# A change to a kernel

A Trainium2 kernel in raw Bass. Each change is traced through the code before it is run; then its result is given, and at the end why.

## The inputs

The reference program's inputs, by name, type and shape:

~~~text
x: float32 [3125, 256]
src: int32 [50000]
dst: int32 [50000]
edge_type_8: int32 [50000]
edge_weight: float32 [50000]
L0_gnn_weight: float32 [256, 256]
L0_gnn_bias: float32 [256]
L1_gnn_weight: float32 [8, 256, 256]
L1_gnn_bias: float32 [256]
~~~

## The kernel

This version passes the check below. Parts that the changes do not touch are left out, as marked.

~~~python
import concourse.bass as bass
from concourse import mybir
from contextlib import ExitStack
def gnn_kernel(nc, x, src, dst, etype, ew, w0, b0, w1, b1, out):
    f32, i32 = mybir.dt.float32, mybir.dt.int32
    bf16, f16, f32r = mybir.dt.bfloat16, mybir.dt.float16, mybir.dt.float32r
    ALU = mybir.AluOpType
    ACT = mybir.ActivationFunctionType
    ds = bass.ds
    P = 128
    N, D = x.shape
    E = src.shape[0]
    R = w1.shape[0]
    KC = D // P
    NB = -(-N // P)
    NFULL = N // P
    NREST = N - NFULL * P
    NP = NB * P
    EP = 125
    EC = E // EP
    CH = 2
    CCS = (200, 200, 110, 135, 155)
    NS = len(CCS)
    CC = max(CCS)
    G = 5
    OFF = [sum(CCS[0 if s < CH else CH:s]) for s in range(NS)]
    TGS = [-(-EP * c // P) for c in CCS]
    TS = [tg + NB - 1 for tg in TGS]
    T, TG = max(TS), max(TGS)
    MS = [sum(TS[:s]) for s in range(NS + 1)]
    GS = [sum(TGS[:s]) for s in range(NS + 1)]
    FR = 4
    SR = FR * G
    LAG = 4
    AH = 5
    OR = 10
    RF = 4
    RING = 4
    RR = 32
    ENDING = 20
    assert EP * EC == E and sum(CCS[:CH]) == EC == sum(CCS[CH:])
    assert all(c % G == 0 and EP * c % P and tg % RF == 0 and t % LAG == 0 and P < t <= 2 * P and RR < tg < 256
               for c, tg, t in zip(CCS, TGS, TS))
    BEHIND = (0, 8, 3, 3, 3)
    def at_step(m, c):
        return c * (TS[m] - ENDING) // CCS[m + 1]
    def columns_at(m, t):
        return [c for c in range(CCS[m + 1]) if at_step(m, c) == t]
    def every(m):
        return 4 if TS[m] > 190 else 2
    def chain(m):
        return every(m) * NB
    def place_step(m, j):
        first, last = chain(m) + 24, TS[m] - ENDING + 2
        return first + j * (last - first) // (PAIRS - 1)
    TU = 5
    SG = 8
    HR = 2
    TAIL = 28
    G1 = R // 2
    CP = 125
    CQ = CCS[0] - CP
    FIRST = [b * 9 // 2 for b in range(NB)]
    MORE = 75
    assert CP % G == 0 and MORE % G == 0 and FIRST[-1] < CP and NB == TU * TU
    def last_apart(s):
        return s == NS - 1
    def begins(s, k):
        return EP * CCS[s] * k // (NB - 1 if last_apart(s) else NB)
    def ends(s, k):
        return TS[s] if k == NB - 1 else begins(s, k + 1) // P + k + 1
    ENDED = [ends(NS - 1, k) for k in range(NB)]
    READY = [ends(CH - 1, k) for k in range(NB)]
    NEED = [[t - min(k for k in range(NB) if t < ends(s, k)) for t in range(TS[s])] for s in range(NS)]
    assert all(0 <= b - a <= 1 for n in NEED for a, b in zip(n, n[1:])) and all(n[-1] == tg - 1 for n, tg in zip(NEED, TGS))
    RANK_UNIT = 32768
    Q = 32
    PARTS = ((0, RANK_UNIT), (Q, P), (2 * Q, 1))
    KP = 3 * Q
    OTHER = 2.0 ** 20
    PAIRS = (NB + 1) // 2
    HEAD = 18
    HELD = 20
    NSF = (5, 5, 2, 2, 2)
    EPS = 1e-5
    KEY_LOW = 16
    table0 = nc.dram_tensor("table0", [NP, D], f32, kind="Internal").ap()
    table1 = nc.dram_tensor("table1", [R * NP, D], f32, kind="Internal").ap()
    tables = (table0, table1)
    scattered = nc.dram_tensor("scattered", [P * T, 2], f32, kind="Internal").ap()
    back_rows = scattered.rearrange("(p t) k -> p (t k)", p=P)
    def col0(s):
        return CP + sum(CCS[1:s]) if s else 0
    ctx = ExitStack()
    with ctx:
        def sb(name, shape, dt=f32):
            return ctx.enter_context(nc.sbuf_tensor(name, shape, dt))
        at = {}
        def sb_under(name, shape, dt=f32):
            at[name] = -(-nc.sbuf_base // 32) * 32
            return sb(name, shape, dt)
        def sb_over(under, name, shape, dt, off=0):
            return nc.alloc_sbuf_tensor_at(name, shape, dt, offset=at[under] + off)
        def sem(name):
            return ctx.enter_context(nc.semaphore(name))
        iota_p = sb("iota_p", [P, P])
        iota_g16 = sb("iota_g16", [P, P, G], f16)
        iota_t16 = sb("iota_t16", [P, T], f16)
        iota_q16 = sb("iota_q16", [P, 4, Q], f16)
        tape = sb("tape", [EP, 4 * Q], bf16)
        rank_w = sb("rank_w", [EP, EP], bf16)
        ident_q = sb("ident_q", [NB, KP])
        sel = sb("sel", [KP, NB], bf16)
        sel_w = sb("sel_w", [KP, NB, EP], bf16)
        part = sb("part", [P, 1])
        ident = sb("ident", [P, P])
        ones = sb("ones", [P, P])
        zeros16 = sb("zeros16", [P, 2 * T], bf16)
        bias1 = sb("bias1", [P, D])
        x_sb = sb_under("x_sb", [P, NB, D])
        x1_sb = sb("x1_sb", [P, NB, D])
        agg1 = x_sb
        st_sum = sb("st_sum", [P, NB])
        st_sq = sb("st_sq", [P, NB])
        st_mean = sb("st_mean", [P, NB])
        st_std = sb("st_std", [P, NB])
        rstd = sb("rstd", [P, NB])
        shift = sb("shift", [P, NB])
        bn6 = sb("bn6", [P, NB, 6])
        mv = sb("mv", [P, NB, 2])
        eps_t = sb("eps_t", [P, 1])
        w1_hi = sb_under("w1_hi", [P, KC, R, D], f32r)
        w1_sb = sb_under("w1_sb", [P, KC, R, D])
        w1_lo = sb_over("w1_sb", "w1_lo", [P, KC, R, D], f32r)
        src_i, dst_i, type_i = (sb(f"edge_i{k}", [EP, EC], i32) for k in range(3))
        ew_part = [sb_under(f"ew_part{k}", [EP, EC]) for k in range(3)]
        bucket = sb("bucket", [EP, CC], f16)
        hi16 = [sb(f"hi16_{k}", [EP, CC], f16) for k in range(2)]
        lo16 = [sb(f"lo16_{k}", [EP, CC], f16) for k in range(2)]
        hi32, lo32 = ([sb_over(f"ew_part{k}", f"{n}32_{k}", [EP, CC], f32, off=j * CC * 4) for k in range(2)]
                      for j, n in enumerate(("hi", "lo")))
        pos_t = [sb(f"pos_t{k}", [EP, CC]) for k in range(2)]
        pos_p = [sb(f"pos_p{k}", [EP, CC], f16) for k in range(2)]
        tmp_i = sb("tmp_i", [EP, CC], i32)
        dec = [sb(f"dec{k}", [P, T]) for k in range(4)]
        scratch = [d[0:EP, 0:CC] for d in dec]
        in_column = sb("in_column", [KP, CC])
        ahead = sb("ahead", [KP, CC])
        first_i = sb("first_i", [KP, CC], i32)
        first16 = sb("first16", [KP, CC], bf16)
        pos_acc = sb("pos_acc", [EP, 2 * CC])
        mask = sb("mask", [EP, NB * CC], bf16)
        step_tile = dec[0][0:1, :]
        col_i = sb("col_i", [KP, 1], i32)
        col_f = sb("col_f", [KP, 1])
        col_first = sb("col_first", [KP, 1])
        col_end = sb("col_end", [KP, 1])
        ended = sb("ended", [NB, T])
        diag = sb("diag", [NB, KP])
        key_row = sb("key_row", [NB, KP])
        key_col = sb("key_col", [NB, 1])
        fewer = sb("fewer", [NB, KP])
        lie_before = sb("lie_before", [NB, KP])
        col_start = sb("col_start", [KP, 1])
        col_rank = sb("col_rank", [KP, 1])
        at_rank = sb("at_rank", [NB, NB])
        ready_off = sb("ready_off", [1, NB], i32)
        done_off = sb("done_off", [1, NB], i32)
        done_row = sb("done_row", [1, NB], i32)
        ready_row = sb("ready_row", [1, NB], i32)
        tile_off = [sb(f"tile_off{k}", [1, T], i32) for k in range(3)]
        order_row = sb("order_row", [NB, KP])
        order_col = sb("order_col", [NB, 1])
        begin_end = sb("begin_end", [NB, 2])
        begin_end_i = sb("begin_end_i", [NB, 2], i32)
        slot_off = [sb(f"slot_off{k}", [1, T], i32) for k in range(3)]
        tile_col = sb("tile_col", [P, 2])
        at_tile = [sb(f"at_tile{k}", [P, 2, TG]) for k in range(2)]
        idx_T = sb("idx_T", [P, 2, P])
        oh_t = sb("oh_t", [EP, SR, T], bf16)
        oh_p = sb("oh_p", [EP, FR, P, G], f16)
        oh_f = [sb(f"oh_f{k}", [EP, FR, P, G], f16) for k in range(2)]
        idx = [sb(f"idx{k}", [P, T], i32) for k in range(2)]
        local = [sb(f"local{k}", [P, T]) for k in range(2)]
        ew_s = [sb(f"ew_s{k}", [P, T]) for k in range(2)]
        rows0 = sb_under("rows", [P, RR, D])
        before = sb_over("rows", "before", [P, P], f32, off=HELD * D * 4)
        bias0 = sb_over("rows", "bias0", [P, D], f32, off=HELD * D * 4 + P * 4)
        past_bias = HELD * D * 4 + P * 4 + D * 4
        ew_f = sb_over("rows", "ew_f", [EP, EC], f32, off=past_bias)
        ew16 = [sb_over("rows", f"ew16_{k}", [EP, EC], bf16, off=past_bias + EC * 4 + k * EC * 2) for k in range(2)]
        assert past_bias + EC * 8 <= RR * D * 4
        w0_sb = sb_over("rows", "w0_sb", [P, KC, D], f32)
        h0 = sb_over("rows", "h0", [P, TU, D], f32, off=2 * D * 4)
        hT0 = sb_over("rows", "hT0", [P, TU, KC, P], f32, off=(2 + TU) * D * 4)
        stage0 = sb_over("rows", "stage0", [P, 2, D], f32, off=(2 + 2 * TU) * D * 4)
        rest0 = (4 + 2 * TU) * D * 4
        pay = sb_over("rows", "pay", [EP, CQ, 2], f32, off=rest0)
        place = sb_over("rows", "place", [EP, CQ], i32, off=rest0 + -(-CQ * 8 // 32) * 32)
        assert rest0 + -(-CQ * 8 // 32) * 32 + CQ * 4 <= HELD * D * 4
        back = sb_over("x_sb", "back", [P, T, 2], f32)
        assert T * 8 <= 2 * D * 4
        rows1 = sb_over("w1_hi", "rows1", [P, RR, D], f32)
        assert RR * D * 4 == 2 * KC * R * D * 4 and at["w1_sb"] == at["w1_hi"] + KC * R * D * 4
        done = rows0[:, 0:NB, :]
        oh_m = sb("oh_m", [P, OR, P])
        oh_f0 = [sb_over("w1_hi" if k < 3 else "w1_sb", f"oh_f0_{k}", [EP, FR, P, G], f16 if k < 2 else bf16,
                         off=k % 3 * FR * P * G * 2) for k in range(5)]
        oh_p0 = sb_over("w1_sb", "oh_p0", [EP, FR, P, G], f16, off=2 * FR * P * G * 2)
        assert 3 * FR * P * G * 2 <= KC * R * D * 4
        stage1 = sb_over("x_sb", "stage1", [P, SG, 2 * D], f32)
        h_ring = sb_over("x_sb", "h_ring", [P, HR, D], f32, off=SG * 2 * D * 4)
        hT_hi = sb_over("x_sb", "hT_hi", [P, HR, KC, P], f32r, off=(SG * 2 + HR) * D * 4)
        hT_lo = sb_over("x_sb", "hT_lo", [P, HR, KC, P], f32r, off=(SG * 2 + 2 * HR) * D * 4)
        assert (SG * 2 + 3 * HR) * D * 4 <= NB * D * 4
        bank = [ctx.enter_context(nc.psum_tensor(f"bank{i}", [P, 512], f32)) for i in range(8)]
        SB = (0, 1, 6)
        RANK = bank[7]
        def bank_h0(k):
            return bank[(5, 3)[k % 2]][:, 0:D].rearrange("p (k n) -> p k n", k=KC)
        def bank_t0(k):
            return bank[(4, 2)[k % 2]][:, 0:D]
        def ring_of(s):
            return (oh_p0, oh_f0) if s < CH else (oh_p, oh_f)
        def sorted_field(s, k):
            return bank[SB[k // 2]][:, k % 2 * TS[s]:(k % 2 + 1) * TS[s]]
        transposed = bank[1][:, 0:D].rearrange("p (k n) -> p k n", k=KC)
        def steps_of(s, h):
            return min(P, TS[s] - h * P)
        def index_steps(s, h):
            return bank[SB[0]][0:steps_of(s, h), h * P:(h + 1) * P]
        def index_tiles(s):
            return bank[SB[0]][:, 2 * P:2 * P + TGS[s]]
        def ring_rows(s):
            return rows1 if s >= CH else rows0
        def table_bank(q):
            return bank[4 + q % 3]
        def totals(s):
            return RANK[0:KP, 0:CCS[s]]
        def place_bank(s, j):
            return (bank[2] if s == 0 and j % 2 else RANK)[0:EP, :]
        def column(k):
            return RANK[0:KP, 320 + k:321 + k]
        def message_bank(m, t):
            pair = t // 2 + (MS[m] - MS[CH] if m >= CH else 0) // 2
            return bank[2 + pair % (2 if m == 1 else 4)][:, t % 2 * D:(t % 2 + 1) * D]
        def message_ring(m, t):
            return RING if m == 1 or m == CH and t < RING else 2 * RING
        s_const = sem("s_const")
        s_ident = sem("s_ident")
        s_zero = sem("s_zero")
        s_zeroed = sem("s_zeroed")
        s_pay = sem("s_pay")
        s_scat = sem("s_scat")
        s_back = sem("s_back")
        s_dst = sem("s_dst")
        s_edges = sem("s_edges")
        s_x = sem("s_x")
        s_w = sem("s_w")
        s_bias = sem("s_bias")
        s_dve = sem("s_dve")
        s_mask = sem("s_mask")
        s_first = sem("s_first")
        s_places = sem("s_places")
        s_min = sem("s_min")
        s_diag = sem("s_diag")
        s_keyrow = sem("s_keyrow")
        s_selected = sem("s_selected")
        s_selw = sem("s_selw")
        s_headstats = sem("s_headstats")
        s_bn = sem("s_bn")
        s_total = sem("s_total")
        s_fewer = sem("s_fewer")
        s_ordered = sem("s_ordered")
        s_ended = sem("s_ended")
        s_tilerow = sem("s_tilerow")
        s_tileoff = sem("s_tileoff")
        s_positions = sem("s_positions")
        s_x1 = sem("s_x1")
        s_agginit = sem("s_agginit")
        s_ohp = sem("s_ohp")
        s_ewpart = sem("s_ewpart")
        s_sortready = sem("s_sortready")
        s_fieldready = sem("s_fieldready")
        s_sortfree = sem("s_sortfree")
        s_sorted = sem("s_sorted")
        s_index = sem("s_index")
        s_decoded = sem("s_decoded")
        s_stats = [sem(f"s_stats{i}") for i in range(2)]
        s_std = [sem(f"s_std{i}") for i in range(2)]
        s_norm = [sem(f"s_norm{i}") for i in range(2)]
        s_h = [sem(f"s_h{i}") for i in range(2)]
        s_tp = [sem(f"s_tp{i}") for i in range(2)]
        s_hT = [sem(f"s_hT{i}") for i in range(2)]
        s_hlo = sem("s_hlo")
        s_whi = sem("s_whi")
        s_wlo = sem("s_wlo")
        s_mm = [sem(f"s_mm{i}") for i in range(2)]
        s_staged = sem("s_staged")
        s_stored0 = [sem(f"s_stored0_{k}") for k in range(2)]
        s_stored1 = [sem(f"s_stored1_{u}") for u in range(SG)]
        s_bankfree = sem("s_bankfree")
        s_agg = sem("s_agg")
        s_recip = sem("s_recip")
        s_idxstep = sem("s_idxstep")
        s_idxturned = sem("s_idxturned")
        s_idxT = sem("s_idxT")
        s_idxtile = sem("s_idxtile")
        s_rows = [sem(f"s_rows{u}") for u in range(RR)]
        s_ohm = sem("s_ohm")
        s_msg = sem("s_msg")
        s_acc = sem("s_acc")
        s_final = sem("s_final")
        s_out = sem("s_out")
        block = ctx.enter_context(nc.Block())
        @block.sync
        def _(sp):
            def edges(a):
                return a.rearrange("(p c) -> p c", p=EP)
            sp.dma_start(dst_i[:, :], edges(dst)).then_inc(s_dst, 16)
            sp.dma_start(src_i[:, :], edges(src)).then_inc(s_edges, 16)
            sp.dma_start(type_i[:, :], edges(etype)).then_inc(s_edges, 16)
            sp.dma_start(ew_f[:, :], edges(ew)).then_inc(s_edges, 16)
            sp.wait_ge(s_const, 2)
            sp.dma_start(x_sb[0:NREST, NFULL, :], x[NFULL * P:N, :]).then_inc(s_x, 16)
            sp.dma_start(x_sb[:, 0:NFULL, :],
                         x[0:NFULL * P, :].rearrange("(b p) d -> p b d", p=P)).then_inc(s_x, 16)
            sp.dma_start(w0_sb[:, :, :], w0.rearrange("(k p) d -> p k d", p=P)).then_inc(s_w, 16)
            sp.dma_start(bias0[:, :], b0.partition_broadcast(P)).then_inc(s_bias, 16)
            sp.dma_start(bias1[:, :], b1.partition_broadcast(P)).then_inc(s_bias, 16)
            sp.wait_ge(s_zero, 1)
            for k in range(2):
                sp.dma_start(back_rows[:, k * T:(k + 1) * T], zeros16[:, :].bitcast(f32)).then_inc(s_zeroed, 16)
            for b in range(NB):
                sp.wait_ge(s_staged, b + 1)
                sp.dma_start(table0[b * P:(b + 1) * P, :], stage0[:, b % 2, :]).then_inc(s_stored0[b % 2], 16)
            sp.wait_ge(s_sorted, CH)
            for k in range(KC):
                sp.dma_start(w1_sb[:, k, :, :],
                             w1[:, k * P:(k + 1) * P, :].rearrange("r p d -> p r d")).then_inc(s_w, 16)
            table1_rows = table1.rearrange("(r n) d -> n r d", r=R)
            sp.wait_ge(s_tileoff, CH)
            for k in range(NB):
                _, (row,) = nc.values_load_multi_w_load_instructions(
                    ready_row[0:1, k:k + 1], engines=[mybir.EngineType.SP], min_val=0, max_val=(NB - 1) * P,
                    skip_runtime_bounds_check_because="ready_row holds block numbers times P")
                for g in range(G1):
                    q = k * G1 + g
                    sp.wait_ge(s_bankfree, q + 1)
                    sp.dma_start(table1_rows[ds(row, P), 2 * g:2 * g + 2, :],
                                 stage1[:, q % SG, :].rearrange("p (r d) -> p r d", r=2)).then_inc(s_stored1[q % SG], 16)
            sp.wait_ge(s_tileoff, NS)
            for k in range(NB - 1):
                _, (row,) = nc.values_load_multi_w_load_instructions(
                    done_row[0:1, k:k + 1], engines=[mybir.EngineType.SP], min_val=0, max_val=(NB - 2) * P,
                    skip_runtime_bounds_check_because="done_row holds block numbers times P, the last block's last")
                sp.wait_ge(s_final, k + 1)
                sp.dma_start(out[ds(row, P), :], done[:, k, :]).then_inc(s_out, 16)
            sp.wait_ge(s_final, NB)
            sp.dma_start(out[NFULL * P:N, :], done[0:NREST, NB - 1, :]).then_inc(s_out, 16)
            sp.wait_ge(s_out, 16 * NB)
        @block.gpsimd
        def _(pool):
            allow = dict(allow_small_or_imprecise_dtypes=True)
            nc.gpsimd.iota(iota_p[:, :], pattern=[[1, P]], base=0, channel_multiplier=0, **allow)
            nc.gpsimd.iota(part[:, :], pattern=[[0, 1]], base=0, channel_multiplier=1, **allow)
            nc.gpsimd.iota(iota_q16[:, :, :], pattern=[[0, 4], [1, Q]], base=0, channel_multiplier=0, **allow)
            nc.gpsimd.iota(iota_t16[:, :], pattern=[[1, T]], base=0, channel_multiplier=0, **allow)
            nc.gpsimd.memset(zeros16[:, :], 0.0).then_inc(s_zero, 1)
            nc.gpsimd.memset(eps_t[:, :], EPS)
            nc.gpsimd.memset(ones[:, :], 1.0).then_inc(s_const, 1)
            nc.gpsimd.memset(x_sb[:, NFULL, :], 0.0).then_inc(s_const, 1)
            nc.gpsimd.iota(iota_g16[:, :, :], pattern=[[1, P], [0, G]], base=0, channel_multiplier=0,
                           **allow).then_inc(s_const, 1)
            pool.wait_ge(s_zeroed, 32)
            pool.wait_ge(s_pay, 1)
            pool.nop(nofuse=True)
            for c in range(CQ):
                pool.indirect_dma_start(
                    out=scattered[:, :], out_offset=bass.IndirectOffsetOnAxis(ap=place[:, c:c + 1], axis=0),
                    in_=pay[:, c, :], in_offset=None).then_inc(s_scat, 16)
            pool.wait_ge(s_scat, 16 * CQ)
            pool.wait_ge(s_h[0], 2)
            pool.wait_ge(s_x1, 2)
            pool.dma_start(back[:, :, :].rearrange("p t k -> p (t k)"), back_rows).then_inc(s_back, 16)
            for k in range(2):
                pool.wait_ge(s_stored0[k], (NB + 1 - k) // 2 * 16)
            def gathers(s, table):
                pool.wait_ge(s_index, s + 1)
                for t in range(TGS[s]):
                    g = GS[s] + t
                    if t % RF == 0:
                        before_t, m = t + RF - 1 - RR, s
                        if before_t < 0 and s not in (0, CH):
                            before_t, m = before_t + TGS[s - 1], s - 1
                        if before_t >= 0:
                            pool.wait_ge(s_msg, MS[m] + min(TS[m] - 1, before_t + NB - 1) + 1)
                        pool.nop(nofuse=True)
                    pool.indirect_dma_start(
                        out=ring_rows(s)[:, g % RR, :], out_offset=None, in_=table[:, :],
                        in_offset=bass.IndirectOffsetOnAxis(ap=idx[s % 2][:, t:t + 1], axis=0),
                    ).then_inc(s_rows[g % RR], 16)
            for s in range(CH):
                gathers(s, table0)
            for q in range(NB * G1 - SG, NB * G1):
                pool.wait_ge(s_stored1[q % SG], 16 * (q // SG + 1))
            for s in range(CH, NS):
                gathers(s, table1)
        @block.scalar
        def _(act):
            act.wait_ge(s_selected, 1)
            nc.scalar.activation(sel_w[:, :, :], sel[:, :].rearrange("p (b e) -> p b e", e=1).broadcast_to([KP, NB, EP]),
                                 ACT.Copy).then_inc(s_selw, 1)
            act.wait_ge(s_x, 32)
            act.wait_ge(s_const, 2)
            def mean(b):
                nc.scalar.activation(x1_sb[:, ds(b, 1), :], x_sb[:, ds(b, 1), :], ACT.Identity, scale=-1.0 / D,
                                     accum_out=st_mean[:, ds(b, 1)]).then_inc(s_stats[0], 1)
            def deviation(b):
                nc.scalar.activation(x1_sb[:, ds(b, 1), :], x_sb[:, ds(b, 1), :], ACT.Square,
                                     bias=st_mean[:, ds(b, 1)],
                                     accum_out=st_sq[:, ds(b, 1)]).then_inc(s_stats[0], 1)
            mean(0)
            with act.Fori(1, HEAD) as b:
                mean(b)
            act.wait_ge(s_stats[0], HEAD)
            deviation(0)
            with act.Fori(1, HEAD) as b:
                deviation(b)
            act.wait_ge(s_stats[0], 2 * HEAD)
            act.wait_ge(s_headstats, 1)
            nc.scalar.activation(st_std[:, :], st_sq[:, :], ACT.Sqrt, bias=eps_t[:, 0:1],
                                 scale=1.0 / D).then_inc(s_std[0], 1)
            def scaled_fields(s, group, r, cols):
                act.wait_ge(s_ohp, group + (col0(s) // G + 1))
                if s == 0:
                    fields = ((4, ew_part[2]),) if cols >= MORE else ((3, ew_part[1]), (4, ew_part[2]))
                elif s < CH:
                    fields = ((2, ew_part[0]), (3, ew_part[1]), (4, ew_part[2]))
                else:
                    fields = ((0, hi32[s % 2]), (1, lo32[s % 2]))
                places, into = ring_of(s)
                for v in range(G):
                    for k, f in fields:
                        last = nc.scalar.activation(into[k][:, r, :, v], places[:, r, :, v], ACT.Copy,
                                                    scale=f[:, cols + v:cols + v + 1])
                    last.then_inc(s_fieldready, 1)
            act.wait_ge(s_norm[0], 1)
# ... lines 449 to 467 left out
            for c in range(FIRST[-1] + 25):
                if c < CP and c % G == 0:
                    scaled_fields(0, c // G, c // G % FR, c)
                table0_part(c)
            def sort_group(s, c):
                scaled_fields(s, c // G, c // G % FR, c + (OFF[s] if s < CH else 0))
            def phase(m):
                for c in range(0, CCS[m + 1], G):
                    sort_group(m + 1, c)
# ... lines 477 to 482 left out
            def table_part(t):
                for k in range(NB):
# ... lines 485 to 503 left out
                    for g in range(G1):
                        if t == READY[k] + 21 + 2 * g:
# ... lines 506 to 509 left out
                            nc.scalar.activation(stage1[:, q % SG, :], table_bank(q)[:, :],
                                                 ACT.Copy).then_inc(s_bankfree, 1)
            act.wait_ge(s_tileoff, CH)
            for t in range(TS[1] + TAIL):
# ... lines 514 to 524 left out
        def _(dve):
            steps = [0]
            def step(ins):
                steps[0] += 1
                ins.then_inc(s_dve, 1)
                dve.wait_ge(s_dve, steps[0])
            V = nc.vector
# ... lines 532 to 546 left out
            def chunk(a, s):
                return a[:, OFF[s]:OFF[s] + CCS[s]]
            def own(a, s):
                return a[:, 0:CCS[s]]
            def buckets(s):
                node = dst_i if s < CH else src_i
                step(V.tensor_scalar(own(tmp_i, s), chunk(node, s), 7, None, ALU.logical_shift_right))
                step(V.tensor_copy(own(bucket, s), own(tmp_i, s)))
# ... lines 555 to 571 left out
            def first_half(s):
                return pos_acc[:, 0:CCS[s]]
            def both_halves(s):
                return pos_acc[:, 0:2 * CCS[s]]
            def masks(s, b):
                V.tensor_scalar(mask[:, b * CCS[s]:(b + 1) * CCS[s]], own(bucket, s), iota_p[0:EP, b:b + 1], None,
                                ALU.is_equal).then_inc(s_mask, 1)
            def count_ahead(s, piece=None):
                if piece in (None, 0):
                    dve.wait_ge(s_total, s + 1)
                    step(V.tensor_copy(own(in_column, s), totals(s)))
                if piece in (None, 1):
                    step(V.tensor_tensor_scan(own(ahead, s), own(in_column, s), own(in_column, s), 0.0, ALU.add, ALU.max))
            def counts(s):
                return ahead[0:NB, CCS[s] - 1:CCS[s]]
# ... lines 587 to 600 left out
            def take_places(s, j):
                dve.wait_ge(s_places, j + (s * PAIRS + 1))
                dve.wait_ge(s_min, j + s * PAIRS)
                acc = first_half(s) if j == PAIRS - 1 else both_halves(s)
                V.tensor_tensor(acc, acc, place_bank(s, j)[:, 0:CCS[s] if j == PAIRS - 1 else 2 * CCS[s]],
                                ALU.min).then_inc(s_min, 1)
            def block_edges(s, piece=None):
                count_ahead(s, piece)
                if piece in (None, 2):
                    V.tensor_scalar(diag[:, :], ident_q[:, :], counts(s), None, ALU.mult).then_inc(s_diag, 1)
            def rank_chain(s, u):
                if 1 <= u <= 3:
                    block_edges(s, u - 1)
                if u == 5:
                    order_keys(s, 0)
                if u == 8:
                    order_keys(s, 1)
                if 12 <= u <= 17:
                    begin_blocks(s, u - 12)
                if u in (21, 22):
                    step_tiles(s, u - 21)
# ... lines 622 to 698 left out
            def over_places(a, c):
                return a[:, c:c + G].rearrange("p (m g) -> p m g", m=1).broadcast_to(group_of)
# ... lines 701 to 713 left out
            def sort_tile(s, c):
                V.tensor_scalar(oh_t[:, c % SR, 0:TS[s]], iota_t16[0:EP, 0:TS[s]], pos_t[s % 2][:, c:c + 1], None,
                                ALU.is_equal).then_inc(s_sortready, 1)
            def steps_wide(a, s):
                return a[:, 0:TS[s]]
# ... lines 719 to 732 left out
            def turn_index(s):
                dve.wait_ge(s_idxturned, s + 1)
                for h in range(2):
                    last = V.tensor_copy(idx_T[0:steps_of(s, h), h, :], index_steps(s, h))
                last.then_inc(s_idxT, 1)
            def tile_index(s):
                dve.wait_ge(s_idxtile, s + 1)
                V.tensor_copy(idx[s % 2][:, 0:TGS[s]], index_tiles(s)).then_inc(s_index, 1)
# ... lines 741 to 756 left out
            def one_hot(s, t):
                slot = (MS[s] + t) % OR
                if s < CH:
                    V.tensor_scalar(oh_m[:, slot, :], iota_p[:, :], local[s % 2][:, t:t + 1],
                                    ew_s[s % 2][:, t:t + 1], ALU.is_equal, ALU.mult).then_inc(s_ohm, 1)
                else:
                    V.tensor_scalar(oh_m[:, slot, :], iota_p[:, :], local[s % 2][:, t:t + 1], None,
                                    ALU.is_equal).then_inc(s_ohm, 1)
            def offsets(s, t):
                _, got = nc.values_load_multi_w_load_instructions(
                    tile_off[s % 3][0:1, t:t + LAG], engines=[mybir.EngineType.DVE], min_val=0,
                    max_val=(NB - 1) * D, skip_runtime_bounds_check_because="step_tiles() clamps them")
                return got
            def accumulate(s, off, t):
                acc = (x1_sb if s < CH else agg1)[:, :, :].rearrange("p b d -> p (b d)")
                dve.wait_ge(s_acc, MS[s] + t + 1)
                V.tensor_tensor(acc[:, ds(off, D)], acc[:, ds(off, D)], message_bank(s, t), ALU.add).then_inc(s_acc, 1)
            def steps_of_phase(m, side=None, summed=None, after=None):
                for t in range(TS[m]):
                    back = (m, t - LAG) if t >= LAG else (m - 1, TS[m - 1] - LAG + t) if m not in (0, CH) else None
                    if back and t % LAG == 0:
                        got = offsets(*back)
                    if back and t % 2 == 0:
                        dve.wait_ge(s_msg, MS[back[0]] + back[1] + 2)
                    if m + 1 < NS:
# ... lines 782 to 791 left out
                    if back:
                        accumulate(back[0], got[t % LAG], back[1])
                        if summed and back[0] == m:
                            summed(back[1] + 1)
                    if after:
                        after(t)
            def last_sums(m, summed=None):
                got = offsets(m, TS[m] - LAG)
                for u in range(LAG):
                    t = TS[m] - LAG + u
                    if u % 2 == 0:
                        dve.wait_ge(s_msg, MS[m] + t + 2)
                    accumulate(m, got[u], t)
                    if summed:
                        summed(t + 1)
            def rank_side(m, t):
                s, gap = m + 2, every(m)
                if t % gap == 1 and t // gap < NB:
                    masks(s, t // gap)
                if chain(m) <= t < chain(m) + 23:
                    rank_chain(s, t - chain(m))
                for j in range(PAIRS):
                    if t == place_step(m, j) + (3 if gap == 4 else 2):
                        take_places(s, j)
            def next_side(m, t):
                u = t - (TS[m] - ENDING)
                s = m + 1
                if u == BEHIND[s] + (3 if s < CH else 2):
                    decode_index(s)
                if u == (13 if s < CH else 9):
                    turn_index(s)
                if u == (14 if s < CH else 11):
                    decode_local(s)
                if u == (16 if s < CH else 13):
                    tile_index(s)
            def both_sides(m):
                def side(t):
                    if m + 2 < NS:
                        rank_side(m, t)
                    if m + 1 < NS:
                        next_side(m, t)
                return side
            def phase(m):
                if m + 2 < NS:
                    buckets(m + 2)
                steps_of_phase(m, side=both_sides(m))
                if m + 2 < NS:
                    keys(m + 2)
                    positions(m + 2)
# ... lines 841 to 879 left out
            def init_block(b):
                V.tensor_tensor(x1_sb[:, ds(b, 1), :], x_sb[:, ds(b, 1), :],
                                bias0[:, :].rearrange("p (b d) -> p b d", b=1), ALU.add).then_inc(s_x1, 1)
            def rank_part(c):
# ... lines 884 to 891 left out
                if c == 62:
                    step_tiles(1)
                if c >= 74 and (c - 74) % 4 == 0:
                    take_places(1, (c - 74) // 4)
            step_tiles(0)
# ... lines 897 to 972 left out
                        skip_runtime_bounds_check_because="done_off holds block numbers times D")
                    got, own = agg_flat[:, ds(off, D)], x1_flat[:, ds(off, D)]
                else:
                    got, own = agg1[:, k, :], x1_sb[:, k, :]
                V.scalar_tensor_tensor(done[:, k, :], got, 0.0, own, ALU.max, ALU.add).then_inc(s_final, 1)
            steps_of_phase(NS - 1, summed=output)
            last_sums(NS - 1, output)
        @block.tensor
        def _(pe):
            TE = nc.tensor
            pe.sem_inc(s_sortfree, SR)
            def count_block(s, b):
                if b == 0 and s:
                    pe.wait_ge(s_min, s * PAIRS)
                    pe.wait_ge(s_tileoff, s)
                pe.wait_ge(s_mask, s * NB + b + 1)
                last = TE.matmul(totals(s), tape[:, NB - 1 - b:NB - 1 - b + KP], mask[:, b * CCS[s]:(b + 1) * CCS[s]],
                                 start=(b == 0), stop=(b == NB - 1))
                if b == NB - 1:
                    last.then_inc(s_total, 1)
            def key_rows(s):
                pe.wait_ge(s_diag, s + 1)
                TE.matmul(RANK[0:NB, 208:208 + KP], ones[0:NB, 0:NB], diag[:, :], start=True,
                          stop=True).then_inc(s_keyrow, 1)
            def begin_blocks(s):
                pe.wait_ge(s_fewer, s + 1)
                kw = dict(start=True, stop=True)
                TE.matmul(column(0), lie_before[:, :], ones[0:NB, 0:1], **kw)
                TE.matmul(column(1), fewer[:, :], ones[0:NB, 0:1], **kw).then_inc(s_ordered, 1)
            def spread_places(s, j):
                bs = range(2 * j, min(2 * j + 2, NB))
                if j == 0:
                    pe.wait_ge(s_first, s + 1)
                    if s:
                        pe.wait_ge(s_tileoff, s + 1)
                    else:
                        pe.wait_ge(s_selw, 1)
                ahead_of = 2 if s == 0 else 1
                if j >= ahead_of:
                    pe.wait_ge(s_min, s * PAIRS + j + 1 - ahead_of)
                into, n_cols = place_bank(s, j), CCS[s]
                TE.matmul(into[:, 0:len(bs) * n_cols], rank_w[:, :], mask[:, bs[0] * n_cols:(bs[-1] + 1) * n_cols],
                          start=True, stop=False)
                for n, b in enumerate(bs):
                    last = TE.matmul(into[:, n * n_cols:(n + 1) * n_cols], sel_w[:, b, :], first16[:, 0:n_cols],
                                     start=False, stop=(n == len(bs) - 1))
                last.then_inc(s_places, 1)
            def step_tiles(s):
                pe.wait_ge(s_ended, s + 1)
                kw = dict(start=True, stop=True)
                TE.matmul(RANK[0:1, 0:TS[s]], part[0:NB, 0:1], ended[:, 0:TS[s]], **kw)
                TE.matmul(RANK[0:1, T:T + TS[s]], col_rank[0:NB, 0:1], ended[:, 0:TS[s]], **kw)
                for h in range(2):
                    n = steps_of(s, h)
                    TE.matmul(RANK[0:n, 2 * T + h:2 * T + h + 1], ended[:, h * P:h * P + n], col_rank[0:NB, 0:1], **kw)
                TE.matmul(RANK[0:1, 448:448 + NB], part[0:NB, 0:1], at_rank[:, :], **kw).then_inc(s_tilerow, 1)
            def turn_index(s):
                pe.wait_ge(s_idxstep, s + 1)
                steps = idx[s % 2][:, :].bitcast(f32)
                for h in range(2):
                    last = TE.transpose(index_steps(s, h), steps[:, h * P:h * P + steps_of(s, h)], ident[:, :])
                last.then_inc(s_idxturned, 1)
            def tile_index(s):
                pe.wait_ge(s_idxT, s + 1)
                for h in range(2):
                    n = steps_of(s, h)
                    last = TE.matmul(index_tiles(s), idx_T[0:n, h, :], at_tile[s % 2][0:n, h, 0:TGS[s]],
                                     start=(h == 0), stop=(h == 1))
                last.then_inc(s_idxtile, 1)
            def sort_edges(s, kind):
                for k in range(0, NSF[s], 2):
                    w = TS[s] * min(2, NSF[s] - k)
                    last = TE.matmul(bank[SB[k // 2]][:, 0:w], zeros16[0:EP, 0:P], zeros16[0:EP, 0:w],
                                     start=(kind == "open"), stop=(kind == "close"))
                if kind == "close":
                    last.then_inc(s_sorted, 1)
            def sort_column(s, c):
                pe.wait_ge(s_fieldready, c + (col0(s) + 1))
                pe.wait_ge(s_sortready, c + (col0(s) + 1))
                _, fields = ring_of(s)
                for k in range(NSF[s]):
                    last = TE.matmul(sorted_field(s, k), fields[k][:, c // G % FR, :, c % G], oh_t[:, c % SR, 0:TS[s]],
                                     start=False, stop=False)
                last.then_inc(s_sortfree, 1)
            rows_flat = [ring_rows(s)[:, :, :].rearrange("p r d -> p (r d)") for s in range(NS)]
            def slots(s, t):
                _, got = nc.values_load_multi_w_load_instructions(
                    slot_off[s % 3][0:1, t:t + LAG], engines=[mybir.EngineType.PE], min_val=0,
                    max_val=(RR - 1) * D, skip_runtime_bounds_check_because="step_tiles() masks them")
                return got
            def step_message(m, t, slot):
                pe.wait_ge(s_ohm, MS[m] + t + 1)
                if t == 0 or NEED[m][t] > NEED[m][t - 1]:
                    g = GS[m] + NEED[m][t]
                    pe.wait_ge(s_rows[g % RR], 16 * (g // RR + 1))
                if t % 2 == 0 and MS[m] + t >= message_ring(m, t):
                    pe.wait_ge(s_acc, MS[m] + t + 3 - message_ring(m, t))
                TE.matmul(message_bank(m, t), oh_m[:, (MS[m] + t) % OR, :], rows_flat[m][:, ds(slot, D)],
                          start=True, stop=True).then_inc(s_msg, 1)
            def phase(m, side=None):
                pe.wait_ge(s_decoded, m + 1)
                sort = m + 1 < NS
                if sort:
                    pe.wait_ge(s_index, m + 1)
                    sort_edges(m + 1, "open")
                for t in range(TS[m]):
                    if t % LAG == 0:
                        got = slots(m, t)
                    step_message(m, t, got[t % LAG])
                    if sort:
                        lag = BEHIND[m + 1]
                        for c in columns_at(m, t - lag):
                            sort_column(m + 1, c)
                        if t == TS[m] - ENDING + lag - 1:
                            sort_edges(m + 1, "close")
                        u = t - (TS[m] - ENDING)
                        if u == (11 if m + 1 < CH else 6):
                            turn_index(m + 1)
                        if u == (15 if m + 1 < CH else 10):
                            tile_index(m + 1)
                    if side:
                        side(t)
                    if m + 2 < NS:
                        ranks(m, t)
            def ranks(m, t):
                s, gap = m + 2, every(m)
                if t % gap == gap - 1 and t // gap < NB:
                    count_block(s, t // gap)
                if t == chain(m) + 4:
                    key_rows(s)
                if t == chain(m) + 9:
                    begin_blocks(s)
                if t == chain(m) + 18:
                    step_tiles(s)
                for j in range(PAIRS):
                    if t == place_step(m, j):
                        spread_places(s, j)
            pe.wait_ge(s_const, 1)
            for b in range(NB):
                count_block(0, b)
            key_rows(0)
            begin_blocks(0)
            for j in range(PAIRS):
                spread_places(0, j)
            pe.wait_ge(s_zero, 1)
            pe.wait_ge(s_w, 16)
            sort_edges(0, "open")
            pe.wait_ge(s_positions, 1)
            step_tiles(0)
            def table0_part(c):
                for b in range(NB):
                    if c == FIRST[b] + 4:
                        pe.wait_ge(s_h[0], b + 1)
                        if b > 1:
                            pe.wait_ge(s_hT[0], b - 1)
                        for j in range(KC):
                            last = TE.transpose(bank_h0(b)[:, j, :], h0[:, b % TU, j * P:(j + 1) * P], ident[:, :])
                        last.then_inc(s_tp[0], 1)
                    if c == FIRST[b] + 15:
                        pe.wait_ge(s_hT[0], b + 1)
                        if b > 1:
                            pe.wait_ge(s_staged, b - 1)
                        for j in range(KC):
                            last = TE.matmul(bank_t0(b), hT0[:, b % TU, j, :], w0_sb[:, j, :],
                                             start=(j == 0), stop=(j == KC - 1))
                        last.then_inc(s_mm[0], 1)
            for c in range(CP):
                sort_column(0, c)
                table0_part(c)
                if c < NB:
                    count_block(1, c)
                if c == 33:
                    key_rows(1)
                if c == 44:
                    begin_blocks(1)
                if c == 54:
                    step_tiles(1)
                if c >= 66 and (c - 66) % 4 == 0 and (c - 66) // 4 < PAIRS:
                    spread_places(1, (c - 66) // 4)
            for c in range(CP, FIRST[-1] + 16):
                table0_part(c)
            sort_edges(0, "close")
            turn_index(0)
            tile_index(0)
            phase(0)
            def table_part(t):
                for k in range(NB):
                    if t == READY[k] + 13:
                        pe.wait_ge(s_h[1], k + 1)
                        if k:
                            pe.wait_ge(s_hlo, k)
                        for j in range(KC):
                            last = TE.transpose(transposed[:, j, :], h_ring[:, k % HR, j * P:(j + 1) * P], ident[:, :])
                        last.then_inc(s_tp[1], 1)
                    half = t - READY[k] - 18
                    if 0 <= half < G1 * KC:
                        g, j = divmod(half, KC)
                        q = k * G1 + g
                        if half == 0:
                            pe.wait_ge(s_hlo, k + 1)
                        if j == 0 and q >= 3:
                            pe.wait_ge(s_bankfree, q - 2)
                        for v, (h, w) in enumerate(((hT_hi, w1_hi), (hT_hi, w1_lo), (hT_lo, w1_hi))):
                            last = TE.matmul(table_bank(q)[:, :], h[:, k % HR, j, :],
                                             w[:, j, 2 * g:2 * g + 2, :].rearrange("p r d -> p (r d)"),
                                             start=(j + v == 0), stop=(j == KC - 1 and v == 2))
                        if j == KC - 1:
                            last.then_inc(s_mm[1], 1)
            pe.wait_ge(s_w, 16 * (1 + KC))
            phase(1, side=table_part)
            pe.wait_ge(s_wlo, KC)
            for t in range(TS[1], TS[1] + TAIL):
                table_part(t)
            for m in range(CH, NS):
                phase(m)
_INS = ['x', 'src', 'dst', 'edge_type_8', 'edge_weight', 'L0_gnn_weight', 'L0_gnn_bias', 'L1_gnn_weight', 'L1_gnn_bias']
_OUTS = [((3125, 256), 'float32')]
def kernel(**inputs):
    import numpy as _np
    import concourse.bacc as _bacc
    from concourse import mybir as _mybir
    from concourse.bass_utils import run_bass_kernel_spmd as _run
    nc = _bacc.Bacc("TRN2", target_bir_lowering=False, num_devices=1)
    arrays, args = {}, []
    for name in _INS:
        a = _np.ascontiguousarray(inputs[name])
        arrays[f"in_{name}_dram"] = a
        args.append(nc.dram_tensor(f"in_{name}_dram", a.shape, _mybir.dt.from_np(a.dtype), kind="ExternalInput").ap())
    for i, (shape, dtype) in enumerate(_OUTS):
        dt = _mybir.dt.from_np(_np.dtype(dtype))
        args.append(nc.dram_tensor(f"out_{i}_dram", shape, dt, kind="ExternalOutput").ap())
    gnn_kernel(nc, *args)
    r = _run(nc, [arrays], core_ids=[0])
    return r.results[0]["out_0_dram"]
~~~

## The check

Each version is built for the chip and then run in the instruction-level simulator with its race detector on. The run must end, and the outputs must be finite and agree with the reference within bounds. A version can fail by a data race, a semaphore race, a deadlock, NaN or inf, wrong values, a read of memory that it has not written, or a refusal by the build. The simulator fills memory that was never written with NaN and refuses most reads of bytes that still belong to an earlier tile. The race detector takes semaphore waits and drains, with what follows from them, as order. Queue order serves between TensorE's matmuls and transposes, except in the row-tile case below; on another engine it does not order a compute instruction's write after an earlier compute instruction's read, whatever the distance. It also counts as data races, when nothing orders them, two engines on one PSUM bank and 32-partition quadrant, reads included; two matmuls from different row tiles of one tiling mode into one bank and quadrant; and two Pool instructions in which different Q7 cores both read or both write the same 16 partitions, the cores being counted from each operand's start partition. A wait on an engine's compute instruction covers its earlier compute instructions. Most reads of SBUF or PSUM bytes last written under another tensor's name are refused, padding included.

## Change 1, to the kernel above

~~~diff
--- before.py
+++ after.py
@@ -234,7 +234,7 @@
         def ring_rows(s):
             return rows1 if s >= CH else rows0
         def table_bank(q):
-            return bank[4 + q % 3]
+            return bank[5 + q % 2]
         def totals(s):
             return RANK[0:KP, 0:CCS[s]]
         def place_bank(s, j):
@@ -243,9 +243,11 @@
             return RANK[0:KP, 320 + k:321 + k]
         def message_bank(m, t):
             pair = t // 2 + (MS[m] - MS[CH] if m >= CH else 0) // 2
-            return bank[2 + pair % (2 if m == 1 else 4)][:, t % 2 * D:(t % 2 + 1) * D]
+            return bank[2 + pair % (3 if m == 1 else 4)][:, t % 2 * D:(t % 2 + 1) * D]
         def message_ring(m, t):
-            return RING if m == 1 or m == CH and t < RING else 2 * RING
+            if m == CH and t < RING:
+                return 2 if t == 0 else RING
+            return 6 if m == 1 else 2 * RING
         s_const = sem("s_const")
         s_ident = sem("s_ident")
         s_zero = sem("s_zero")
@@ -1170,8 +1172,8 @@
                         q = k * G1 + g
                         if half == 0:
                             pe.wait_ge(s_hlo, k + 1)
-                        if j == 0 and q >= 3:
-                            pe.wait_ge(s_bankfree, q - 2)
+                        if j == 0 and q >= 2:
+                            pe.wait_ge(s_bankfree, q - 1)
                         for v, (h, w) in enumerate(((hT_hi, w1_hi), (hT_hi, w1_lo), (hT_lo, w1_hi))):
                             last = TE.matmul(table_bank(q)[:, :], h[:, k % HR, j, :],
                                              w[:, j, 2 * g:2 * g + 2, :].rearrange("p r d -> p (r d)"),
~~~

### Trace

1. Hunks in order.
   - `table_bank(q)`: banks 4, 5, 6 become banks 5, 6.
   - `message_bank`: for m == 1 the pairs turn over 3 banks (2, 3, 4) where they turned over 2 (2, 3).
   - `message_ring`: m == 1 gives 6 where it gave 4. m == CH gives 2 at t == 0 and 4 at t = 1..3. Everything else stays 8.
   - PE `table_part`: the wait on `s_bankfree` starts at q >= 2 with value q - 1.

2. Sizes. NB = 25, D = 256, KC = 2, G1 = 4 for R = 8. `TGS` = 196, 196, 108, 132, 152 and `TS` = 220, 220, 132, 156, 176, so `MS` = 0, 220, 440, 572, 728, 904. One bank holds two messages of 256 fp32.

3. Table banks. Does a table matmul overwrite a bank before it is evacuated? q = 2 writes bank 5, last used by q = 0, and waits for `s_bankfree` >= 1. q = 3 writes bank 6 and waits for 2. q = 99 waits for 98, so q = 97 has been copied out. The distance of 2 matches `q - 1`. ACT's copy uses the same `table_bank(q)` and increments `s_bankfree`; its wait is in left-out lines.

4. Do banks 5 and 6 meet others in phase 1? Sorting s = 2 has `NSF` = 2, hence only bank 0; `transposed` is bank 1; RANK is bank 7; messages use 2, 3, 4. Bank 5 last held phase-0 pair 107 (t = 214, 215). `READY[0]` = 1000 // 128 + 1 = 8, so the first table matmul comes at t = 26, far past the PE wait at t = 0 for `s_acc` >= 217. No clash there.

5. What does a value of `s_acc` mean? `accumulate` has `dve.wait_ge(s_acc, MS[s] + t + 1)` and then increments, so the count reads g + 2 once global message g has been added. The PE wait `MS[m] + t + 3 - message_ring(m, t)` therefore guarantees sums through global message (MS + t) + 1 - ring.

6. Middle of phase 1. t = 100 is pair 50, 50 % 3 = 2, bank 4. Its last user is pair 47 (t = 94, 95). The wait guarantees through t = 95. Steady state holds with ring 6.

7. First trips of phase 1. Phase 0 ends with pair 106 in bank 4, 107 in bank 5, 108 (t = 216, 217) in bank 2 and 109 (t = 218, 219) in bank 3. Phase 1 at t = 0 is pair 0, bank 2, previous user messages 216 and 217. The wait is 220 + 3 - 6 = 217, which guarantees sums only through message 215. The earlier ring of 4 gave 219, hence message 217. At t = 2, bank 3, the wait is 219, guaranteeing 217, while bank 3 holds 218 and 219. At t = 4, bank 4 held 212 and 213 and the wait of 221 covers them.

8. Does something else order DVE's reads of 216..219 before these PE writes? Those reads are `accumulate(0, ...)` at DVE's phase-1 steps 0 to 3 (`back = (m - 1, TS[m - 1] - LAG + t)`). PE's entry waits are `s_w`, `s_decoded` >= 2 (`decode_local` at u = 14, phase-0 step 214) and `s_index` >= 2 (u = 16, step 216). All are issued before DVE reaches accumulate 216. `s_rows` depends on gathers whose waits are on `s_index` and `s_msg`, which say nothing of sums 216..219. `sort_column(2, 0)` first comes at t = 3, after both messages.

9. That leaves `pe.wait_ge(s_ohm, MS[m] + t + 1)`. The call of `one_hot` is in left-out lines of `steps_of_phase`. The printed part shows that those lines stand before `if back: accumulate(...)`, and `AH = 5` with `OR = 10` slots fits one-hots issued ahead. Nothing printed puts one-hot (1, 0) behind accumulate 217. DVE's own wait for `s_msg` >= 218 at step 0 orders message 217 before the read, not the read before message 220.

10. Effect: message 220 with `start=True` may write bank 2 while VectorE reads 216 or 217 there. The Trainium skill's PSUM page says TensorE and VectorE on one bank and quadrant at once collide, and nothing orders the pair.

11. Phase 1 to 2. Phase 1 ends with pair 108 in bank 2 and 109 in bank 3. m = 2, t = 0, bank 2: wait 440 + 3 - 2 = 441, all sums through 439. t = 2 waits 442 + 3 - 4 = 441, fine. t = 4, bank 4: ring 8 gives 439, through 437, and bank 4's last messages are 434 and 435. t = 6, bank 5: table copies precede the stores that Pool awaits before its table1 gathers. `last_sums` needs no phase-2 message, so 441 closes no cycle.

12. Weighing. The table banks, the steady ring and the second boundary hold. The first boundary, four banks to three, needs a distance of 4 and is given 6, leaving two PE writes unordered against DVE reads. The forecast is a data race on PSUM banks 2 and 3 at the start of phase 1; wrong sums could only follow from the same fault.

Verdict before the run: it fails with a data race (chance of passing: 5 in 100).

### Result

The version failed with a data race.

~~~text
PsumBankConflict: PSUM bank conflict (core 0): DVE READ(bank2) and the earlier PE WRITE(bank2) both use PSUM bank 2, partitions 0-31, and nothing orders them: the earlier instruction is PE instruction #2181 and engine DVE is only synchronized with PE instructions through #2176.
Prior Instruction I-23551 :  PE Matmult out=[dt.float32@bank2_set+256:[[512, 128], [1, 256]]] in=[dt.float32@rows_set:R[PE_tmp_23549][[8192, 128], [1, 256]], dt.float32@oh_m_set+128:[[1280, 128], [1, 128]]] start_tensor_calc=True stop_tensor_calc=True tile_size=(128, 128) tile_position=(0, 0)  update:S[s_msg]++1
Current Instruction I-10177 : DVE TensorTensor out=[dt.float32@x1_sb_set:R[DVE_tmp_10180][[6400, 128], [1, 256]]] in=[dt.float32@x1_sb_set:R[DVE_tmp_10180][[6400, 128], [1, 256]], dt.float32@bank2_set:[[512, 128], [1, 256]]] op=AluOpType.add  update:S[s_acc]++1
~~~

## Trying a fix

Steps 7 to 10 found this: PE #2181 is message 221 (one-hot slot 1, upper half of bank 2), and the DVE read is message 216, synchronized only through #2176, message 217. A repair needs distance 4 for t < 4 of phase 1, in `message_ring`.

~~~diff
--- before.py
+++ after.py
@@ -248,5 +248,5 @@
             if m == CH and t < RING:
                 return 2 if t == 0 else RING
-            return 6 if m == 1 else 2 * RING
+            return (RING if t < RING else 6) if m == 1 else 2 * RING
         s_const = sem("s_const")
         s_ident = sem("s_ident")
~~~

At t = 0 and 2 the waits become 219 and 221, so sums through 217 and 219 precede the writes to banks 2 and 3. At t = 4 the distance 6 still covers bank 4. Both restored waits stood in the passing kernel, so no new cycle is expected. The remaining risk is the pair of table banks: ACT's copies must keep one step ahead, and their waits are in left-out lines. Chance of passing: 90 in 100.

The patched version passed the check.

The pass confirms that the wait at t = 0, now 219, orders what the detector reported in bank 2, and that the pair of table banks closes no cycle in the simulator. The wait at t = 2, now 221, does the same for bank 3, which the message does not name. The patched version was not run on a chip. The patch cures the fault and adds no more order than those banks need. It gives up only the longer distance for the first four steps of phase 1. The table-bank hunk was not tested alone.

## Why change 1 failed

Two engines that use one PSUM bank and quadrant must be ordered against each other; the check states this rule. The Trainium skill's PSUM page measures the breach on trn2 as a collision with status 1004 and wrong read data. Before the change, `message_ring` gave `RING` for all of m == 1, which also covered the first trips. A chip is exposed (not run).

The trace in hindsight. Step 7 decided it, with the waits of 217 and 219 at the phase boundary, and step 8 ruled out the other printed waits.

Step 12 is false in "leaving two PE writes unordered": by step 7's own numbers four are, 220 and 221 against bank 2, 222 and 223 against bank 3.

Step 9 rested on the left-out call of `one_hot`; the message settles that `s_ohm` does not order the pair in bank 2. For bank 3 that is inferred, since the message names bank 2 alone. Step 11's finding on the second boundary and step 3's on the smaller table rotation agree with the pass, since the patched version keeps both. The wait for 441 at t = 0 of phase 2 is stricter than bank 2 needs: 439 already covers message 437, the last one there.

To carry over. When one phase's PSUM ring gets a different number of banks, compute for its first trips which messages of the previous phase last used each bank, and check that some wait puts their reads before the new writes; the steady-state distance need not do so.
